# A change to a kernel

A Trainium2 kernel in raw Bass. Each change is traced through the code before it is run; then its result is given, and at the end why.

## The inputs

The reference program's inputs, by name, type and shape:

~~~text
L0_attn_x: float32 [8, 512, 128]
L0_attn_Wq: float32 [128, 1024]
L0_attn_Wk: float32 [128, 1024]
L0_attn_Wv: float32 [128, 1024]
L0_attn_pre_proj: float32 [16, 16]
L0_attn_post_proj: float32 [16, 16]
L0_attn_mem_k: float32 [16, 16, 64]
L0_attn_mem_v: float32 [16, 16, 64]
L0_attn_Wo: float32 [1024, 128]
L0_attn_bo: float32 [128]
L0_ffn_W1: float32 [8, 128, 256]
L0_ffn_b1: float32 [8, 256]
L0_ffn_W3: float32 [8, 128, 256]
L0_ffn_b3: float32 [8, 256]
L0_ffn_W2: float32 [8, 256, 128]
L0_ffn_b2: float32 [8, 128]
L0_ffn_Wg: float32 [128, 8]
L0_ffn_bg: float32 [8]
L0_ffn_Wf: float32 [128, 128]
L0_ffn_bf: float32 [128]
L1_attn_norm_w: float32 [128]
L1_attn_norm_b: float32 [128]
L1_attn_qkv_w: float32 [384, 128]
L1_attn_qkv_b: float32 [384]
L1_attn_proj_w: float32 [128, 128]
L1_attn_proj_b: float32 [128]
L1_ffn_Wr: float32 [128, 8]
L1_ffn_W1: float32 [8, 128, 512]
L1_ffn_b1: float32 [8, 512]
L1_ffn_W2: float32 [8, 512, 128]
L1_ffn_b2: float32 [8, 128]
~~~

## The kernel

This version passes the check below. Parts that the changes do not touch are left out, as marked.

~~~python
import itertools
from contextlib import ExitStack
import numpy as np
import concourse.bass as bass
from concourse import mybir
F32 = mybir.dt.float32
F32R = mybir.dt.float32r
U32 = mybir.dt.uint32
BF16 = mybir.dt.bfloat16
ALU = mybir.AluOpType
ACT = mybir.ActivationFunctionType
AX = mybir.AxisListType
P = 128
B, T, C = 8, 512, 128
NT = T // P
H, DH, NM = 16, 64, 16
HC = H * DH // P
NIT = H // 2
E0, HID0 = 8, 256
E1, HID1 = 8, 512
# ... lines 21 to 31 left out
UNITS = 2 * NT
# ... lines 33 to 43 left out
    def __init__(self, sem, per_row, preset=0):
        self.sem, self.per_row, self.preset = sem, per_row, preset
    def at(self, b, n):
        return b * self.per_row + (n + self.preset)
def build(nc, x, Wq, Wk, Wv, pre, post, mem_k, mem_v, Wo, bo, W1, b1, W3, b3, W2, b2, Wg, bg, Wf, bf,
          norm_w, norm_b, qkv_w, qkv_b, proj_w, proj_b, Wr, V1, c1, V2, c2, out, x0_slots, y0_slots, x_slots, y_slots):
    with ExitStack() as ctx:
# ... lines 51 to 57 left out
        tr = ps("tr", [P, 512])
        sa = ps("sa", [P, 512])
        mb = ps("mb", [P, 512])
# ... lines 61 to 64 left out
        bo_row = sb("bo_row", [1, 1, C])
        ones_row = sb("ones_row", [1, P])
# ... lines 67 to 75 left out
        wr = sb("wr", [P, E1])
# ... lines 77 to 79 left out
        before = sb("before", [P, P], BF16)
        ones_h = sb("ones_h", [P, P], BF16)
# ... lines 82 to 116 left out
        xn = xn_xn1[:, 0, :, :]
        xn1 = xn_xn1[:, 1, :, :]
        xnT = sb("xnT", [P, T])
# ... lines 120 to 128 left out
        wv = sb("wv", [P, NT, 2, C])
# ... lines 130 to 138 left out
        memT = sb("memT", [P, T])
        y0_pick = sb("y0_pick", [P, 2, NT, C])
        sg = sb("sg", [P, NT, C])
        xn1T = sb("xn1T", [P, T])
        lg1 = sb("lg1", [P, NT, E1])
# ... lines 144 to 146 left out
        pos = sb("pos", [P, NT, E1])
# ... lines 148 to 150 left out
        at = sb("at", [P, 4, PICKS])
# ... lines 152 to 157 left out
        def flat(a):
            return a[:, :, :].rearrange("p a n -> p (a n)")
# ... lines 160 to 243 left out
        def sig(name, per_row, preset=0):
            return Signal(sem(name), per_row, preset)
# ... lines 246 to 279 left out
        mem_kept = sig("mem_kept", NIT * UNITS, 4)
        g_ready = [sig("g0_ready", NIT), sig("g1_ready", NIT)]
        key_high = sig("key_high", NIT * 2)
        misc_ready = sig("misc_ready", NIT * 4)
        misc_free = sig("misc_free", NIT * 4)
        sc_ready = sig("sc_ready", NIT * UNITS)
        top_done = sig("top_done", NIT * UNITS)
        nmax_ready = sig("nmax_ready", NIT * UNITS)
        exp_done = sig("exp_done", NIT * UNITS)
        kept_ready = sig("kept_ready", NIT * UNITS, 4)
        rden_ready = sig("rden_ready", NIT * UNITS)
        attn_ready = sig("attn_ready", NIT * UNITS, 4)
        tr_ready = sig("tr_ready", NIT * UNITS, 4)
        attnT_ready = sig("attnT_ready", NIT * UNITS, 1)
        av_done = sig("av_done", NIT * UNITS, 4)
        xn_loaded = sig("xn_loaded", 16)
        xnT_ps = sig("xnT_ps", 1)
        xnT_ready = sig("xnT_ready", 1)
        x_high = sig("x_high", 1)
        x_low = sig("x_low", 1)
        memT_ps = sig("memT_ps", 2)
# ... lines 301 to 306 stand in the diff
        var_ready = sig("var_ready", 1)
        rstd_ready = sig("rstd_ready", 1)
        xn1_ready = sig("xn1_ready", 1)
        xn1_kept = sig("xn1_kept", 16)
        xn1T_ps = sig("xn1T_ps", 1)
        xn1T_ready = sig("xn1T_ready", 1)
        logit_ps = sig("logit_ps", 1)
        logit_ready = sig("logit_ready", 1)
        lg1_read = sig("lg1_read", 1)
# ... lines 316 to 359 left out
        mbs = [mb[:, :], bank(4)]
# ... lines 361 to 366 left out
        def keep_slot(a, u):
            return a[:, KEEP_AT[u % NT]:KEEP_AT[u % NT + 1]]
        def turn_slot(a, u):
            return a[:, TURN_AT[u % NT]:TURN_AT[u % NT + 1]]
        def entry(name, it):
            if name == "keys0":
                return 4 * it + 1 if it == 0 else 4 * it
            if name == "values1":
                return 4 * it + 5 if it < NIT - 1 else 4 * it + 4
            return 4 * it + {"keys1": 2, "values0": 3}[name]
        def misc_done(b, it, name):
            return misc_ready.sem, misc_ready.at(b, entry(name, it))
        def misc_left(b, it, name):
            return misc_free.sem, misc_free.at(b, entry(name, it))
# ... lines 381 to 384 left out
        def _(sp):
# ... lines 386 to 389 left out
            def heads_by_half(a, half):
                return a.rearrange("(c two) k -> two c k", two=2)[half:half + 1].to_broadcast([DH, HC, H])
# ... lines 392 to 406 left out
            for h in range(P // NM):
                sp.dma_start(pre_row[h * NM:(h + 1) * NM], pre.rearrange("(g h) k -> h g k", g=2)[h:h + 1].to_broadcast(
# ... lines 409 to 414 left out
            small = [(wf, Wf), (b2T, b2), (bf_b[:, :], row(bf).partition_broadcast(P)),
                     (bo_row[:, 0, :], row(bo)), (qkv_raw, qkv_w), (projT[:, :], proj_w),
# ... lines 417 to 419 left out
                     (wr[:, :], Wr), (c1c[:, :, :], c1)]
# ... lines 421 to 425 left out
            sp.dma_start(x0_slots.rearrange("(p r) c -> p (r c)", p=P).rearrange("p (k n) -> p k n", n=T),
                         flat(sg).unsqueeze(1).to_broadcast([P, SLOTS0 * C // P // T, T])).then_inc(slots0_cleared, 16)
# ... lines 428 to 433 left out
            for i, b_ in enumerate((b1, b3)):
                sp.dma_start(b13_b[:, :, i * HID0:(i + 1) * HID0],
                             b_.rearrange("(a e) n -> a e n", a=1).to_broadcast([P, E0, HID0])).then_inc(biases_in, 16)
            sp.dma_start(x1_all.rearrange("p b (t c) -> p (b t) c", c=C), x.rearrange("b (t p) c -> p (b t) c", p=P)
                         ).then_inc(x1_in, 16)
            sp.dma_start(x_slots.rearrange("(p r) c -> p (r c)", p=P).rearrange("p (k n) -> p k n", n=T),
                         flat(sg).unsqueeze(1).to_broadcast([P, SLOTS * C // P // T, T])).then_inc(slots_cleared, 16)
# ... lines 441 to 454 left out
            def keep_xn1(b):
                sp.wait_ge(xn1_ready.sem, xn1_ready.at(b - 1, 1))
                sp.dma_start(xn_all[:, bass.ds(b - 1, 1), :].rearrange("p o n -> p (o n)"), flat(xn1)
                             ).then_inc(xn1_kept.sem, 16)
            def next_xn(b):
                sp.wait_ge(xnT_ps.sem, xnT_ps.at(b, 1))
                sp.dma_start(flat(xn), xn_all[:, bass.ds(b + 1, 1), :].rearrange("p o n -> p (o n)")
                             ).then_inc(xn_loaded.sem, 16)
            sp.dma_start(flat(xn), xn_all[:, 0, :]).then_inc(xn_loaded.sem, 16)
# ... lines 464 to 497 left out
        def _(pool):
# ... lines 499 to 526 left out
            pool.memset(ones_row[:, :], 1.0).then_inc(consts, 1)
# ... lines 528 to 558 left out
            for d in range(DUOS0):
# ... lines 560 to 563 left out
                pool.tensor_tensor(hu0[d % 2].rearrange("p (j n) -> p j n", j=2), hb0[d % 2][:, :, 0:HID0],
                                   hb0[d % 2][:, :, HID0:2 * HID0], ALU.mult).then_inc(hu0_ready, 1)
# ... lines 566 to 579 left out
            def next_g(it, k):
                pool.tensor_copy(k_hl[:, :, k, 0:NM], g_hl[:, it % NIT, k, :, :]).then_inc(g_ready[k].sem, 1)
# ... lines 582 to 594 left out
            def picks(b):
                def each(a):
                    return a.unsqueeze(1).to_broadcast([P, 2, NT, E1])
# ... lines 598 to 600 left out
                pool.nop(nofuse=True)
# ... lines 602 to 605 left out
                yield
                pool.tensor_tensor(as_picks(0), pick[:, :, :, :], each(pr1[:, :, :]), ALU.mult)
                pool.tensor_tensor(as_picks(1), pick[:, :, :, :], each(pos[:, :, :]), ALU.mult)
                pool.tensor_tensor(picked[:, 2, :, :], pick[:, :, :, :].rearrange("p k t e -> p (k t) e"),
                                   e_base[:, :].unsqueeze(1).to_broadcast([P, PICKS, E1]), ALU.mult)
                yield
# ... lines 612 to 616 left out
                yield
                pool.drain()
                pool.tensor_scalar(at[:, 0, :], of_pick[:, 1, :], float(CAP - 1), b_base[:, 0:1], ALU.min, ALU.add)
                pool.tensor_scalar(at[:, 1, :], of_pick[:, 1, :], float(CAP) - 0.5, THROWN, ALU.is_ge, ALU.mult)
# ... lines 621 to 623 left out
                pool.nop(nofuse=True)
                pool.tensor_tensor(p_pick[:, bass.ds(b - 1, 1), :].rearrange("p o n -> p (o n)"), of_pick[:, 0, :], at[:, 2, :], ALU.mult)
                yield
# ... lines 627 to 632 left out
                yield
            def scatter(n):
                pool.indirect_dma_start(
                    out=x_slots, out_offset=bass.IndirectOffsetOnAxis(ap=put_at[:, n:n + 1], axis=0),
                    in_=xn1[:, n % NT, :], in_offset=None, bounds_check=SLOTS - 1, oob_is_err=False
# ... lines 638 to 641 left out
            def normalise(b, n, u):
                t = u % NT
                src, dst = keep_slot(kept, u), turn_slot(attn, u)
                it, head = divmod(u, UNITS)
                pool.wait_ge(rden_ready.sem, rden_ready.at(b, n))
                pool.wait_ge(tr_ready.sem, tr_ready.at(b, n - 4))
                pool.nop(nofuse=True)
                pool.tensor_scalar(dst, src[:, NM:NM + P * (t + 1)], rden[:, t:t + 1], 1.0, ALU.mult, ALU.mult
                                   ).then_inc(attn_ready.sem, 1)
                if u == 0:
                    pool.wait_ge(memT_ps.sem, memT_ps.at(b, 0))
                    pool.nop(nofuse=True)
                pool.tensor_scalar(attn_mem[:, t, 2 * (it % NIT) + head // NT, :], src[:, 0:NM],
                                   rden[:, t:t + 1], 1.0, ALU.mult, ALU.mult).then_inc(mem_kept.sem, 1)
            def row(b, tail, last=False):
                def norm(it, u):
                    v = it * UNITS + u
                    normalise(b, v + 1, v)
                def gather0(n):
                    pool.indirect_dma_start(
                        out=y0_pick[:, n // NT, n % NT, :], out_offset=None, in_=y0_slots,
                        in_offset=bass.IndirectOffsetOnAxis(ap=put0[:, n:n + 1], axis=0)).then_inc(y0_taken.sem, 16)
                routing = picks(b) if tail else None
                for it in range(NIT):
                    for u in range(UNITS):
                        if it or u or tail:
                            norm(it, u - 1)
                        if not tail and it + 1 < NIT and u in (2, 5):
                            split_m(it + 1, int(u == 5))
                        if last and 1 <= it <= 4 and u == 5:
# ... lines 672 to 674 left out
                        if u == 0:
                            pool.wait_ge(sc_ready.sem, sc_ready.at(b, it * UNITS))
                            pool.nop(nofuse=True)
                            next_g(it, 1)
                        if u == 4:
                            pool.wait_ge(sc_ready.sem, sc_ready.at(b, it * UNITS + 4))
                            pool.nop(nofuse=True)
# ... lines 682 to 688 stand in the diff
                        if 1 <= it <= 4 and u in (3, 6):
                            gather0(2 * (it - 1) + (u == 6))
                        if tail and it == 1 and u == 2:
                            root(b)
                        if tail and (it, u) in ((5, 5), (5, 6), (5, 7), (6, 0), (6, 1)):
                            next(routing)
                        if tail and (it, u) in SCATTER_AT:
# ... lines 696 to 699 left out
            row(B - 1, True, last=True)
# ... lines 701 to 724 left out
        def _(act):
            def copied(dst, src, stage, scale=1.0):
                act.wait_ge(su_pe, stage)
                act.activation(dst, src, ACT.Copy, scale=scale).then_inc(su_act, 1)
            def folds(first, dst):
                with act.Fori(0, 2) as i:
                    for j in range(2):
                        act.wait_ge(chunk_read.sem, (2 * HC) * i + ((first + j + 2) * HC))
                        act.activation(dst[:, bass.ds(4 * i + 2 * j, 2), :, :].rearrange("p a k c -> p (a k c)"),
                                       bank(j), ACT.Copy).then_inc(fold_copied.sem, 1)
            for r in range(B):
# ... lines 736 to 738 left out
                act.activation(xn0T[r % 2], (tr, sa)[r % 2][:, :], ACT.Copy).then_inc(xn0T_ready, 1)
# ... lines 740 to 745 left out
            for half in range(2):
                for j in range(4):
                    rows, at = slice(half * DH, (half + 1) * DH), (2 * j + half) * NM
                    ins = act.activation(mem_k_diag[rows, :, j, at:at + NM], mem_kT[rows, :, j, :], ACT.Copy)
# ... lines 750 to 756 left out
            for q, src in enumerate((mb[:, :], bank(4), bank(0), bank(1))):
                copied(w2f[:, 2 * q:2 * q + 2, :, :].rearrange("p e m c -> p (e m c)"), src, 4 + q, scale=0.5)
            for q, src in enumerate((bank(3), sa[:, :])):
                copied(b2f_b[:, 4 * q:4 * q + 4, :].rearrange("p e c -> p (e c)"), src, 8 + q)
            def high0(q):
# ... lines 762 to 764 left out
                act.activation(x0T_hl[q % 2][0], tr[:, :], ACT.Copy).then_inc(x0T_high, 1)
# ... lines 766 to 770 left out
            def turned0(d):
# ... lines 772 to 774 left out
                act.activation(hh0T[d % 2], sa[:, :], ACT.Copy).then_inc(hh0T_ready, 1)
            def y0_out(q):
# ... lines 777 to 779 left out
                act.activation(y0_sb[q % 2], mbs[q % 2], ACT.Copy).then_inc(y0_copied, 1)
# ... lines 781 to 788 left out
                if d >= 4 and d % 2 == 0:
                    y0_out(d // 2 - 2)
            def evacuate(b, it, name, dst):
                act.wait_ge(*misc_done(b, it, name))
# ... lines 793 to 799 stand in the diff
                act.activation(x_hl[:, 0, :], xnT[:, :], ACT.Copy).then_inc(x_high.sem, 1)
            def keys(b, it, k):
                evacuate(b, it, f"keys{k}", k_hl[:, 0, k, NM:KEYS]).then_inc(key_high.sem, 1)
            def exps(b, n, u):
                t = u % NT
                src, w = score_slot(u)
                act.wait_ge(nmax_ready.sem, nmax_ready.at(b, n))
                act.activation(keep_slot(ex, u), src, ACT.Exp, bias=nmax[:, t:t + 1]).then_inc(exp_done.sem, 1)
            def turned(b, n, u):
                t = u % NT
                act.wait_ge(tr_ready.sem, tr_ready.at(b, n))
                act.wait_ge(av_done.sem, av_done.at(b, n - 4))
# ... lines 812 to 835 stand in the diff
                    turned(b, -2, -3)
                keys(b, 0, 0)
                if tail:
                    turned(b, -1, -2)
# ... lines 840 to 868 stand in the diff
            with act.Fori(1, B - 1) as b:
                row(b, True)
            row(B - 1, True, last=True)
            for u in (-3, -2, -1):
                turned(B, u + 1, u)
            for _ in row_tail(B):
                pass
            def high(e):
# ... lines 877 to 879 left out
                act.activation(xT_hl[e % 2][0][:, 0:T], tr[:, :], ACT.Copy)
                act.activation(xT_hl[e % 2][0][:, T:ROWS_E], sa[:, 0:P], ACT.Copy).then_inc(xT_ready.sem, 1)
# ... lines 882 to 893 left out
            def hnorm(r):
                act.wait_ge(hn_ready.sem, r + 1)
                act.wait_ge(hT_ps.sem, r + 1)
                act.activation(hnT[r % 2], bank(0), ACT.Copy).then_inc(hT_ready.sem, 1)
            hnorm(0)
            for r in range(B + 1):
                if r < B:
# ... lines 901 to 903 left out
                    act.activation(cw[:, r % 2, :], tr[:, 0:C], ACT.Exp, bias=cmax[:, r % 2:r % 2 + 1], scale=float(1.0 / np.sqrt(T))
# ... lines 905 to 910 left out
                if r < B:
                    act.wait_ge(cwT_ps.sem, r + 1)
                    act.activation(cwT[:, r % 2, :], sa[:, 0:C], ACT.Copy).then_inc(cwT_ready.sem, 1)
                    act.wait_ge(aT_ps.sem, r + 1)
                    act.activation(aT[r % 2], bank(2), ACT.Copy).then_inc(aT_ready.sem, 1)
        @block.vector
        def _(dve):
# ... lines 918 to 931 left out
            for t in range(BLOCKS):
# ... lines 933 to 935 left out
                ins = dve.tensor_scalar(xb, xb, mv[:, t, 0:1], rstd[:, t:t + 1], ALU.subtract, ALU.mult)
                if t % NT == NT - 1:
                    ins.then_inc(xn0_ready, 1)
            def top2(pr, lg, rank, red_, a, b_, ties, n, exps):
# ... lines 940 to 942 left out
                dve.tensor_tensor(lg, lg, red_.unsqueeze(2).to_broadcast([P, n, E0]), ALU.subtract).then_inc(exps[0], 1)
                dve.wait_ge(exps[1], exps[2])
# ... lines 945 to 948 left out
                dve.tensor_tensor(pr, pr, red_.unsqueeze(2).to_broadcast([P, n, E0]), ALU.mult)
                dve.drain()
                other = pr.unsqueeze(2).to_broadcast([P, n, E0, E0])
                own = pr.unsqueeze(3).to_broadcast([P, n, E0, E0])
# ... lines 953 to 1022 left out
            def scale_chunks(first, src, col):
                with dve.Fori(0, 2) as i:
                    for j in range(2):
                        for c in range(HC):
                            dve.wait_ge(chunk_read.sem, (2 * HC) * i + ((first + j) * HC + c + 1))
                            dve.nop(nofuse=True)
                            dve.tensor_tensor(scaled[:, c, :, :], src[:, c, :].unsqueeze(1).to_broadcast([P, 4, C]),
                                              col[:, c, bass.ds(8 * i + 4 * j, 4)].unsqueeze(2).to_broadcast([P, 4, C]),
                                              ALU.mult).then_inc(chunk_ready, 1)
# ... lines 1032 to 1035 left out
            for g in range(2):
                ins = dve.scalar_tensor_tensor(out=pre_mix[:, g, :, :], in0=pre_row[:, g, :].unsqueeze(2).to_broadcast([P, H, NM]),
                                               scalar=float(DH) ** -0.5,
                                               in1=same_slot.unsqueeze(1).to_broadcast([P, H, NM]), op0=ALU.mult, op1=ALU.mult)
# ... lines 1040 to 1045 left out
            dve.tensor_scalar(qkvT[:, :, :].rearrange("p a c -> p (a c)"), qkv_raw, norm_w_col, None, ALU.mult)
            dve.drain()
            for s in (mem_kept, kept_ready, attn_ready, tr_ready, attnT_ready, av_done):
# ... lines 1049 to 1051 left out
            def low0(q):
                dve.wait_ge(x0T_high, q + 1)
                dve.tensor_tensor(x0T_hl[q % 2][1], tr[:, :], x0T_hl[q % 2][0], ALU.subtract).then_inc(x0T_low, 1)
# ... lines 1055 to 1063 left out
            def silu0(d):
                dve.wait_ge(th0_ready, d + 1)
                dve.scalar_tensor_tensor(out=hh0[d % 2], in0=hh0[d % 2], scalar=1.0, in1=hu0[d % 2],
                                         op0=ALU.add, op1=ALU.mult).then_inc(hh0_ready, 1)
# ... lines 1068 to 1077 left out
            def x_lows(b):
                dve.wait_ge(x_high.sem, x_high.at(b, 1))
                dve.tensor_tensor(x_hl[:, 1, :], xnT[:, :], x_hl[:, 0, :], ALU.subtract).then_inc(x_low.sem, 1)
            def keys_low(b, it, k):
                dve.wait_ge(key_high.sem, key_high.at(b, 2 * it + k + 1))
                dve.nop(nofuse=True)
                dve.tensor_tensor(k_hl[:, 1, k, NM:KEYS], mb[:, :], k_hl[:, 0, k, NM:KEYS], ALU.subtract
                                  ).then_inc(misc_free.sem, 1)
            def top(b, n, u):
# ... lines 1087 to 1089 left out
                dve.nop(nofuse=True)
                dve.max(top8[:, t, :], src).then_inc(top_done.sem, 1)
                dve.wait_ge(top_done.sem, top_done.at(b, n))
                dve.tensor_scalar(nmax[:, t:t + 1], top8[:, t, 0:1], -1.0, None, ALU.mult
                                  ).then_inc(nmax_ready.sem, 1)
            def keep(b, n, u):
                t = u % NT
                src, w = score_slot(u)
                dve.wait_ge(exp_done.sem, exp_done.at(b, n))
                dve.wait_ge(mem_kept.sem, mem_kept.at(b, n - 4))
                dve.scalar_tensor_tensor(out=keep_slot(kept, u), in0=src, scalar=top8[:, t, 7:8],
                                         in1=keep_slot(ex, u), op0=ALU.is_ge, op1=ALU.mult,
                                         accum_out=den[:, t:t + 1]).then_inc(kept_ready.sem, 1)
                dve.wait_ge(kept_ready.sem, kept_ready.at(b, n))
                dve.reciprocal(rden[:, t:t + 1], den[:, t:t + 1]).then_inc(rden_ready.sem, 1)
            def row_tail(b):
                r = b - 1
                dve.wait_ge(y0_taken.sem, y0_taken.at(r, 16 * PICKS))
                for t in range(NT):
                    dve.scalar_tensor_tensor(out=facc[:, t, :], in0=y0_pick[:, 0, t, :], scalar=p0_pick[:, bass.ds(r, 1), t],
                                             in1=bf_b[:, :], op0=ALU.mult, op1=ALU.add)
                yield
                dve.drain()
                for t in range(NT):
                    ins = dve.scalar_tensor_tensor(out=facc[:, t, :], in0=y0_pick[:, 1, t, :],
                                                   scalar=p0_pick[:, bass.ds(r, 1), NT + t],
                                                   in1=facc[:, t, :], op0=ALU.mult, op1=ALU.add)
                ins.then_inc(z0_ready.sem, 1)
                yield
                dve.wait_ge(gate_tanh.sem, gate_tanh.at(r, 1))
# ... lines 1120 to 1129 stand in the diff
                dve.tensor_tensor(x1, flat(sg), x1, ALU.add)
                yield
                dve.drain()
                for t in range(NT):
                    dve.bn_stats(stats[:, t, :], x1_all[:, bass.ds(r, 1), t * C:(t + 1) * C].rearrange("p o n -> p (o n)"))
                yield
# ... lines 1136 to 1139 left out
                dve.tensor_scalar(veps[:, 0:NT], mv[:, 0:NT, 1], EPS, None, ALU.add).then_inc(var_ready.sem, 1)
                yield
                dve.wait_ge(rstd_ready.sem, rstd_ready.at(r, 1))
                for t in range(NT):
                    ins = dve.tensor_scalar(xn1[:, t, :], x1_all[:, bass.ds(r, 1), t * C:(t + 1) * C].rearrange("p o n -> p (o n)"),
# ... lines 1145 to 1154 stand in the diff
                                  ALU.subtract).then_inc(logit_ready.sem, 1)
                yield
                dve.wait_ge(gexp_done.sem, gexp_done.at(r, 1))
                dve.tensor_reduce(red[:, 0:NT], pr1[:, :, :], AX.X, ALU.add)
                dve.drain()
                dve.reciprocal(red[:, 0:NT], red[:, 0:NT])
                yield
                dve.drain()
                dve.tensor_tensor(pr1[:, :, :], pr1[:, :, :], red[:, 0:NT].unsqueeze(2).to_broadcast([P, NT, E1]), ALU.mult)
                yield
                dve.drain()
                other = pr1[:, :, :].unsqueeze(2).to_broadcast([P, NT, E1, E1])
                own = pr1[:, :, :].unsqueeze(3).to_broadcast([P, NT, E1, E1])
                dve.tensor_tensor(cmpa[:, :, :, :], other, own, ALU.is_gt)
                dve.tensor_tensor(cmpb[:, :, :, :], other, own, ALU.is_equal)
                yield
                dve.drain()
                dve.tensor_tensor(cmpb[:, :, :, :], cmpb[:, :, :, :],
                                  ties1[:, :, :].unsqueeze(1).to_broadcast([P, NT, E1, E1]), ALU.mult)
                yield
                dve.drain()
                dve.tensor_tensor(cmpa[:, :, :, :], cmpa[:, :, :, :], cmpb[:, :, :, :], ALU.add)
                yield
# ... lines 1178 to 1181 left out
                yield
                dve.wait_ge(scattered.sem, scattered.at(r, 16 * PICKS))
                dve.wait_ge(xn1_kept.sem, xn1_kept.at(r, 16))
                yield
            DVE_TAIL = {(0, 0): 1, (0, 1): 1, (0, 2): 1, (0, 3): 1, (0, 5): 1, (0, 7): 1, (1, 0): 1, (1, 3): 1,
                        (3, 3): 1, (3, 7): 1, (4, 0): 1, (4, 1): 1, (4, 2): 1, (4, 4): 1, (4, 6): 1, (7, 7): 1}
            def row(b, tail, last=False):
                rest = row_tail(b) if tail else None
                if tail:
                    keep(b, 0, -1)
                keys_low(b, 0, 0)
                for it in range(NIT):
                    for u in range(UNITS):
                        v = it * UNITS + u
# ... lines 1196 to 1207 stand in the diff
            dve.wait_ge(x1_in, 16)
            x_lows(0)
            row(0, False)
            with dve.Fori(1, B - 1) as b:
                row(b, True)
            row(B - 1, True, last=True)
            keep(B, 0, -1)
# ... lines 1215 to 1224 left out
            def low(e):
                dve.wait_ge(xT_ready.sem, e + 1)
                dve.tensor_tensor(xT_hl[e % 2][1][:, 0:T], tr[:, :], xT_hl[e % 2][0][:, 0:T], ALU.subtract)
                dve.tensor_tensor(xT_hl[e % 2][1][:, T:ROWS_E], sa[:, 0:P], xT_hl[e % 2][0][:, T:ROWS_E], ALU.subtract
# ... lines 1229 to 1235 left out
            def y_of(e):
# ... lines 1237 to 1240 left out
                dve.tensor_tensor(y_sb[e % 2][:, 0:NT, :], mbs[0].rearrange("p (s c) -> p s c", c=C),
                                  c2_e.to_broadcast([P, NT, C]), ALU.add)
                dve.tensor_tensor(y_sb[e % 2][:, NT:NS, :], mbs[1][:, 0:C].rearrange("p (s c) -> p s c", c=C),
                                  c2_e.to_broadcast([P, NS - NT, C]), ALU.add).then_inc(y_ready.sem, 1)
# ... lines 1245 to 1256 left out
            def hnorm(r):
# ... lines 1258 to 1260 left out
                for t in range(NT):
                    ins = dve.tensor_scalar(hn[r % 2][:, t, :], xn_all[:, r, t * C:(t + 1) * C], mv1[:, r, t, 0:1],
                                            rstd1[:, r, t:t + 1], ALU.subtract, ALU.mult)
# ... lines 1264 to 1266 left out
            for r in range(B + 1):
                last = r - 1
                if r < B:
                    dve.wait_ge(qk_ps.sem, r + 1)
                    for j in range(2):
                        ins = dve.tensor_tensor(
                            qk[r % 2][:, 2 * j:2 * j + 2, :, :].rearrange("p t a c -> p t (a c)"),
                            mbs[j].rearrange("p (t n) -> p t n", t=2),
                            qk_bias[:, :, :].rearrange("p a c -> p (a c)").unsqueeze(1).to_broadcast([P, 2, 2 * C]), ALU.add)
                    ins.then_inc(qk_ready.sem, 1)
                if r:
                    dve.wait_ge(proj_ps.sem, r)
                    dve.tensor_tensor(s1[last % 2], bank(3), s1[last % 2], ALU.add).then_inc(s1_ready.sem, 1)
                if r < B:
                    dve.wait_ge(cw_ps.sem, r + 1)
                    dve.tensor_reduce(cmax[:, r % 2:r % 2 + 1], tr[:, 0:C], AX.X, ALU.max)
                    dve.drain()
                    dve.tensor_scalar(cmax[:, r % 2:r % 2 + 1], cmax[:, r % 2:r % 2 + 1], float(-1.0 / np.sqrt(T)), None, ALU.mult
                                      ).then_inc(cmax_ready.sem, 1)
                    dve.tensor_tensor(s1[r % 2].rearrange("p (t c) -> p t c", t=NT), xn_all[:, r, :].rearrange("p (t c) -> p t c", t=NT),
                                      pb_b[:, :].unsqueeze(1).to_broadcast([P, NT, C]), ALU.add)
                if r + 1 < B:
                    hnorm(r + 1)
                if r:
                    got = y_pick[last % 3]
                    dve.wait_ge(taken[last % 3].sem, 16 * PICKS * (last // 3 + 1))
                    for t in range(NT):
                        dve.tensor_scalar(z[:, t * C:(t + 1) * C], got[:, 0, t, :], p_pick[:, last, t:t + 1], None, ALU.mult)
# ... lines 1295 to 1307 left out
                if r:
                    dve.wait_ge(z_tanh.sem, r)
                    dve.scalar_tensor_tensor(out=zg, in0=zg, scalar=1.0, in1=z, op0=ALU.add, op1=ALU.mult)
                    if last >= 2:
                        dve.wait_ge(stored[last % 2], 16 * (last // 2))
# ... lines 1313 to 1315 left out
                    dve.tensor_tensor(y_out[last % 2], zg, x1_all[:, last, :], ALU.add).then_inc(out_ready.sem, 1)
        @block.tensor
        def _(pe):
# ... lines 1319 to 1327 left out
            def turn(dst, src):
                for t in range(NT):
                    ins = pe.transpose(dst[:, t * P:(t + 1) * P], src[:, t * C:(t + 1) * C], ident[:, :])
                return ins
            pe.wait_ge(consts, 1)
            pe.wait_ge(loaded_v, 16 * N_V)
            for r in range(B + 1):
                if r < B:
# ... lines 1336 to 1338 left out
                    turn((tr, sa)[r % 2], xn_all[:, r, :]).then_inc(xn0T_ps, 1)
# ... lines 1340 to 1350 left out
            for t in range(BLOCKS):
                n = BLOCKS - t
                ins = pe.matmul(bank(2)[:, (t + 1) * E0:(BLOCKS + 1) * E0], ones_h[:, :],
                                chosen0[:, t:t + 1, :].to_broadcast([P, n, E0]), start=False, stop=(t == BLOCKS - 1),
                                skip_group_check=True)
# ... lines 1356 to 1379 left out
            for q, dst in enumerate((mb[:, :], bank(4), bank(0), bank(1))):
# ... lines 1381 to 1385 left out
            for q, dst in enumerate((bank(3), sa[:, :])):
                for j in range(4):
                    ins = pe.matmul(dst[:, j * C:(j + 1) * C], b2T[:, 4 * q + j:4 * q + j + 1].to_broadcast([P, P]), wf,
# ... lines 1389 to 1391 left out
            pe.matmul(bank(2)[:, 0:2 * C], norm_b_col.to_broadcast([P, P]), qkv_raw[:, 0:2 * C], start=True, stop=True)
# ... lines 1393 to 1396 left out
            def turned0(q):
# ... lines 1398 to 1400 left out
                turn(tr, xg0[q % 2].rearrange("p s c -> p (s c)")).then_inc(xg0_turned, 1)
# ... lines 1402 to 1416 left out
            def hh_turned0(d):
# ... lines 1418 to 1420 left out
                turn(sa, hh0[d % 2]).then_inc(hh0T_ps, 1)
# ... lines 1422 to 1445 left out
            def scores(b, n, u):
                t = u % NT
                it, k = u // UNITS, u % UNITS // NT
                dst, w = score_slot(u)
                if u % NT == 0:
                    pe.wait_ge(g_ready[k].sem, g_ready[k].at(b, it + 1))
                    pe.wait_ge(*misc_left(b, it, f"keys{k}"))
                pe.wait_ge(kept_ready.sem, kept_ready.at(b, n - 4))
                cut = w if w <= 512 else w - 256
                for lo, hi in ((0, cut), (cut, w)):
                    if lo == hi:
                        continue
                    for i, (a, m) in enumerate(PARTS):
                        pe.matmul(dst[:, lo:hi], x_hl[:, a, t * P:(t + 1) * P], k_hl[:, m, k, lo:hi],
# ... lines 1460 to 1469 stand in the diff
                ins.then_inc(tr_ready.sem, 1)
            def attend(b, n, u):
                t = u % NT
                k = u % UNITS // NT
                pe.wait_ge(attnT_ready.sem, attnT_ready.at(b, n))
                src = turn_slot(attnT, u)
                for j in range(t + 1):
                    ins = pe.matmul(sa[:, t * C:(t + 1) * C], src[:, j * P:(j + 1) * P], wv[:, j, k, :],
                                    start=False, stop=False, skip_group_check=True)
                ins.then_inc(av_done.sem, 1)
            def misc(b, it, name, guard, pieces):
                pe.wait_ge(*guard)
                for at, width, lhsT, rhs, start, stop in pieces:
                    ins = pe.matmul(mb[:, at:at + width], lhsT, rhs, start=start, stop=stop)
                ins.then_inc(misc_ready.sem, 1)
                return misc_left(b, it, name)
            def keys(b, it, k, guard, first):
                if first:
                    pe.wait_ge(mt_split, 2 * it + k + 1)
                return misc(b, it, f"keys{k}", guard, [(0, T, mt_hl[:, it, k, w, :], x_hl[:, m, :], i == 0, i == 2)
                                                       for i, (w, m) in enumerate(PARTS)])
            def values(b, it, k, guard):
                return misc(b, it, f"values{k}", guard, [(t * C, C, xnT[:, t * P:(t + 1) * P], n_all[:, it, k, :], True, True)
                                                         for t in range(NT)])
            def x_turned(b, guard):
                if guard is not None:
# ... lines 1496 to 1507 stand in the diff
            def mem_attend(b, g):
                pe.wait_ge(memT_ready.sem, memT_ready.at(b, g + 1))
                for t in range(NT):
                    ins = pe.matmul(sa[:, t * C:(t + 1) * C], memT[:, t * P:(t + 1) * P], r_all[:, g, :],
                                    start=False, stop=(g == 1), skip_group_check=True)
                return ins
            def xn1_turned(b, guard):
# ... lines 1515 to 1527 stand in the diff
                pe.wait_ge(*guard)
# ... lines 1529 to 1540 stand in the diff
                pe.wait_ge(x_low.sem, x_low.at(b, 1))
                guard = keys(b, 0, 0, guard, not tail)
                if tail:
                    turned(b, -1, -2)
                    attend(b, -2, -3)
# ... lines 1546 to 1567 stand in the diff
                                    turned(b, 0, -1)
                                    attend(b, -1, -2)
# ... lines 1570 to 1594 stand in the diff
            row(0, False)
            with pe.Fori(1, B - 1) as b:
                row(b, True)
            row(B - 1, True, last=True)
            for u in (-3, -2, -1):
# ... lines 1600 to 1606 stand in the diff
                pe.wait_ge(xg_loaded[e % 2], 16 * (e // 2 + 1))
                if e:
                    pe.wait_ge(xT_low.sem, e)
                for s in range(NS):
                    dst = tr[:, s * P:(s + 1) * P] if s < NT else sa[:, 0:P]
# ... lines 1612 to 1640 left out
            pe.wait_ge(*guard)
# ... lines 1642 to 1656 left out
            def hn_turned(r):
# ... lines 1658 to 1660 left out
                turn(bank(0), flat(hn[r % 2])).then_inc(hT_ps.sem, 1)
# ... lines 1662 to 1664 left out
            for r in range(B + 1):
# ... lines 1666 to 1683 left out
                if r < B:
# ... lines 1685 to 1687 left out
                    for t in range(NT):
                        ins = pe.matmul(tr[:, 0:C], qk[r % 2][:, t, 0, :], qk[r % 2][:, t, 1, :], start=(t == 0), stop=(t == NT - 1))
# ... lines 1690 to 1695 left out
                    pe.transpose(sa[:, 0:C], cw[:, r % 2, :], ident[:, :]).then_inc(cwT_ps.sem, 1)
# ... lines 1697 to 1732 left out
        args.append(nc.dram_tensor(name, (n, C), F32, kind="Internal").ap())
# ... lines 1734 to 1736 left out
~~~

## The check

Each version is built for the chip and then run in the instruction-level simulator with its race detector on. The run must end, and the outputs must be finite and agree with the reference within bounds. A version can fail by a data race, a semaphore race, a deadlock, NaN or inf, wrong values, a read of memory that it has not written, or a refusal by the build. The simulator fills memory that was never written with NaN and refuses most reads of bytes that still belong to an earlier tile.

## Change 1, to the kernel above

~~~diff
--- before.py
+++ after.py
@@ -301,6 +301,7 @@
         memT_ready = sig("memT_ready", 2)
         s0_ready = sig("s0_ready", 1)
         sa_read = sig("sa_read", 1)
+        s0_used = sig("s0_used", 1)
         y0_taken = sig("y0_taken", 16 * PICKS)
         z0_ready = sig("z0_ready", 1)
         gate_tanh = sig("gate_tanh", 1)
@@ -682,7 +683,7 @@
                             next_g(it + 1, 0)
                         if it == 0 and u == 7:
                             if tail:
-                                pool.wait_ge(z0_ready.sem, z0_ready.at(b - 1, 1))
+                                pool.wait_ge(s0_used.sem, s0_used.at(b - 1, 1))
                             pool.nop(nofuse=True)
                             pool.tensor_copy(put0[:, :], take0[:, bass.ds(b, 1), :].rearrange("p o n -> p (o n)"))
                             pool.drain()
@@ -793,7 +794,7 @@
                 return act.activation(dst, mb[:, :], ACT.Copy)
             def x_turned(b):
                 act.wait_ge(xnT_ps.sem, xnT_ps.at(b, 1))
-                act.activation(xnT[:, :], mb[:, :], ACT.Copy).then_inc(xnT_ready.sem, 1)
+                act.activation(xnT[:, :], tr[:, :], ACT.Copy).then_inc(xnT_ready.sem, 1)
             def x_highs(b):
                 act.wait_ge(xnT_ready.sem, xnT_ready.at(b, 1))
                 act.wait_ge(sc_ready.sem, sc_ready.at(b, 0))
@@ -812,24 +813,31 @@
                 act.activation(turn_slot(attnT, u), tr[:, 0:P * (t + 1)], ACT.Copy).then_inc(attnT_ready.sem, 1)
             def mem_turned(b, g):
                 act.wait_ge(memT_ps.sem, memT_ps.at(b, g + 1))
-                act.activation(memT[:, :], mb[:, :], ACT.Copy).then_inc(memT_ready.sem, 1)
+                act.activation(memT[:, :], tr[:, :], ACT.Copy).then_inc(memT_ready.sem, 1)
             def row_tail(b):
                 act.wait_ge(z0_ready.sem, z0_ready.at(b - 1, 1))
                 act.activation(sg[:, :, :], facc[:, :, :], ACT.Tanh, scale=0.5).then_inc(gate_tanh.sem, 1)
                 yield
                 mem_turned(b - 1, 1)
                 yield
+                act.wait_ge(s0_ready.sem, s0_ready.at(b - 1, 1))
+                act.activation(y0_pick[:, 0, :, :].rearrange("p t c -> p (t c)"), sa[:, :], ACT.Copy).then_inc(sa_read.sem, 1)
+                yield
                 act.wait_ge(xn1T_ps.sem, xn1T_ps.at(b - 1, 1))
-                act.activation(xn1T[:, :], mb[:, :], ACT.Copy).then_inc(xn1T_ready.sem, 1)
+                act.activation(xn1T[:, :], tr[:, :], ACT.Copy).then_inc(xn1T_ready.sem, 1)
+                yield
+                act.wait_ge(logit_ps.sem, logit_ps.at(b - 1, 1))
+                act.activation(lg1[:, :, :], tr[:, 0:NT * E1].rearrange("p (t e) -> p t e", t=NT), ACT.Copy
+                               ).then_inc(lg1_read.sem, 1)
                 yield
                 act.wait_ge(logit_ready.sem, logit_ready.at(b - 1, 1))
                 act.activation(pr1[:, :, :], lg1[:, :, :], ACT.Exp).then_inc(gexp_done.sem, 1)
                 yield
                 act.wait_ge(pos_ps.sem, pos_ps.at(b - 1, 1))
-                act.activation(pos[:, :, :].rearrange("p t e -> p (t e)"), mb[:, 0:NT * E1], ACT.Copy
+                act.activation(pos[:, :, :].rearrange("p t e -> p (t e)"), tr[:, 0:NT * E1], ACT.Copy
                                ).then_inc(pos_ready.sem, 1)
                 yield
-            ACT_TAIL = {(0, 1): 1, (0, 2): 1, (2, 2): 1, (3, 6): 1, (5, 2): 1}
+            ACT_TAIL = {(0, 0): 1, (0, 1): 1, (0, 2): 1, (2, 2): 1, (3, 2): 1, (3, 6): 1, (5, 2): 1}
             def row(b, tail, last=False):
                 rest = row_tail(b) if tail else None
                 if tail:
@@ -840,29 +848,29 @@
                 for it in range(NIT):
                     for u in range(UNITS):
                         v = it * UNITS + u
-                        if it == NIT - 1 and u == 7 and not last:
-                            x_highs(b + 1)
-                        exps(b, v + 1, v)
                         if it == 0 and u < 3:
                             if u == 0 and tail:
                                 turned(b, 0, -1)
                         else:
                             turned(b, v - 2, v - 3)
+                        if it == NIT - 1 and u == 7 and not last:
+                            x_highs(b + 1)
+                        exps(b, v + 1, v)
                         if u == 0:
                             keys(b, it, 1)
-                        if u == 1 or u == 6:
-                            k = int(u == 6)
+                        if u == 4 and it + 1 < NIT:
+                            keys(b, it + 1, 0)
+                        if u == 3 or (u == 7 and it + 1 < NIT) or (u == 4 and it == NIT - 1):
+                            k = int(u != 3)
                             act.wait_ge(av_done.sem, av_done.at(b, it * UNITS + (k - 1) * NT))
                             evacuate(b, it, f"values{k}", wv[:, :, k, :]).then_inc(misc_free.sem, 1)
-                            if it == NIT - 1 and u == 6 and not last:
-                                x_turned(b + 1)
-                        if u == 4 and it + 1 < NIT:
-                            keys(b, it + 1, 0)
-                        if it == 4 and u == 3:
-                            mem_turned(b, 0)
+                        if it == NIT - 1 and u == 5 and not last:
+                            x_turned(b + 1)
                         if tail:
                             for _ in range(ACT_TAIL.get((it, u), 0)):
                                 next(rest)
+                        if it == 4 and u == 2:
+                            mem_turned(b, 0)
             x_turned(0)
             x_highs(0)
             row(0, False)
@@ -1120,10 +1128,9 @@
                 dve.scalar_tensor_tensor(out=sg[:, :, :], in0=sg[:, :, :], scalar=1.0, in1=facc[:, :, :], op0=ALU.add, op1=ALU.mult)
                 yield
                 dve.drain()
-                dve.wait_ge(s0_ready.sem, s0_ready.at(r, 1))
-                dve.scalar_tensor_tensor(out=sg[:, :, :], in0=sg[:, :, :], scalar=0.5,
-                                         in1=sa[:, :].rearrange("p (t c) -> p t c", t=NT),
-                                         op0=ALU.mult, op1=ALU.mult).then_inc(sa_read.sem, 1)
+                dve.wait_ge(sa_read.sem, sa_read.at(r, 1))
+                dve.scalar_tensor_tensor(out=sg[:, :, :], in0=sg[:, :, :], scalar=0.5, in1=y0_pick[:, 0, :, :],
+                                         op0=ALU.mult, op1=ALU.mult).then_inc(s0_used.sem, 1)
                 yield
                 x1 = x1_all[:, bass.ds(r, 1), :].rearrange("p o n -> p (o n)")
                 dve.drain()
@@ -1145,10 +1152,7 @@
                                             mv[:, t, 0:1], rstd[:, t:t + 1], ALU.subtract, ALU.mult)
                 ins.then_inc(xn1_ready.sem, 1)
                 yield
-                dve.wait_ge(logit_ps.sem, logit_ps.at(r, 1))
-                dve.tensor_copy(lg1[:, :, :], mb[:, 0:NT * E1].rearrange("p (t e) -> p t e", t=NT)
-                                ).then_inc(lg1_read.sem, 1)
-                dve.drain()
+                dve.wait_ge(lg1_read.sem, lg1_read.at(r, 1))
                 dve.tensor_reduce(red[:, 0:NT], lg1[:, :, :], AX.X, ALU.max)
                 dve.drain()
                 dve.tensor_tensor(lg1[:, :, :], lg1[:, :, :], red[:, 0:NT].unsqueeze(2).to_broadcast([P, NT, E1]),
@@ -1196,12 +1200,12 @@
                         top(b, v + 1, v)
                         if it == NIT - 1 and u == 7 and not last:
                             x_lows(b + 1)
-                        if v:
-                            keep(b, v, v - 1)
                         if u == 1:
                             keys_low(b, it, 1)
                         if u == 5 and it + 1 < NIT:
                             keys_low(b, it + 1, 0)
+                        if v:
+                            keep(b, v, v - 1)
                         if tail:
                             for _ in range(DVE_TAIL.get((it, u), 0)):
                                 next(rest)
@@ -1460,10 +1464,10 @@
                                   start=(i == 0), stop=(i == 2 and hi < w), skip_group_check=True)
                 pe.matmul(dst[:, w - P:w], ident_h[:, :], causal[:, :], start=False, stop=True,
                           skip_group_check=True).then_inc(sc_ready.sem, 1)
-            def turned(b, n, u):
+            def turned(b, n, u, tr_left=None):
                 t = u % NT
                 pe.wait_ge(attn_ready.sem, attn_ready.at(b, n))
-                pe.wait_ge(attnT_ready.sem, attnT_ready.at(b, n - 1))
+                pe.wait_ge(*(tr_left or (attnT_ready.sem, attnT_ready.at(b, n - 1))))
                 src = turn_slot(attn, u)
                 for j in range(t + 1):
                     ins = pe.transpose(tr[:, j * P:(j + 1) * P], src[:, j * P:(j + 1) * P], ident[:, :])
@@ -1496,12 +1500,13 @@
                     pe.wait_ge(*guard)
                 pe.wait_ge(xn_loaded.sem, xn_loaded.at(b, 16))
                 pe.nop(nofuse=True)
-                turn(mb, flat(xn)).then_inc(xnT_ps.sem, 1)
+                turn(tr, flat(xn)).then_inc(xnT_ps.sem, 1)
+                return xnT_ready.sem, xnT_ready.at(b, 1)
             def mem_turned(b, g, guard):
                 pe.wait_ge(*guard)
                 pe.wait_ge(mem_kept.sem, mem_kept.at(b, NIT * UNITS * (g + 1) // 2))
                 for t in range(NT):
-                    ins = pe.transpose(mb[:, t * P:(t + 1) * P],
+                    ins = pe.transpose(tr[:, t * P:(t + 1) * P],
                                        attn_mem[:, t, 8 * g:8 * g + 8, :].rearrange("p h m -> p (h m)"), ident[:, :])
                 ins.then_inc(memT_ps.sem, 1)
                 return memT_ready.sem, memT_ready.at(b, g + 1)
@@ -1515,13 +1520,13 @@
                 pe.wait_ge(*guard)
                 pe.wait_ge(xn1_ready.sem, xn1_ready.at(b - 1, 1))
                 pe.nop(nofuse=True)
-                turn(mb, flat(xn1)).then_inc(xn1T_ps.sem, 1)
+                turn(tr, flat(xn1)).then_inc(xn1T_ps.sem, 1)
                 return xn1T_ready.sem, xn1T_ready.at(b - 1, 1)
             def logits(b, guard):
                 pe.wait_ge(*guard)
                 pe.wait_ge(xn1T_ready.sem, xn1T_ready.at(b - 1, 1))
                 for t in range(NT):
-                    ins = pe.matmul(mb[:, t * E1:(t + 1) * E1], xn1T[:, t * P:(t + 1) * P], wr[:, :], start=True, stop=True)
+                    ins = pe.matmul(tr[:, t * E1:(t + 1) * E1], xn1T[:, t * P:(t + 1) * P], wr[:, :], start=True, stop=True)
                 ins.then_inc(logit_ps.sem, 1)
                 return lg1_read.sem, lg1_read.at(b - 1, 1)
             def positions(b, guard):
@@ -1529,12 +1534,13 @@
                 pe.wait_ge(chosen_ready.sem, chosen_ready.at(b - 1, 1))
                 for t in range(NT):
                     for s in range(t + 1):
-                        ins = pe.matmul(mb[:, t * E1:(t + 1) * E1], before[:, :] if s == t else ones_h[:, :],
+                        ins = pe.matmul(tr[:, t * E1:(t + 1) * E1], before[:, :] if s == t else ones_h[:, :],
                                         chosen[:, s, :], start=(s == 0), stop=(s == t))
                 ins.then_inc(pos_ps.sem, 1)
                 return pos_ready.sem, pos_ready.at(b - 1, 1)
             def row(b, tail, last=False):
-                guard = (xnT_ready.sem, xnT_ready.at(b, 1))
+                guard = (misc_free.sem, misc_free.at(b, 0)) if tail else (xnT_ready.sem, xnT_ready.at(b, 1))
+                tr_left = None
                 if tail:
                     turned(b, -2, -3)
                     attend(b, -3, -4)
@@ -1546,22 +1552,11 @@
                 for it in range(NIT):
                     for u in range(UNITS):
                         v = it * UNITS + u
-                        if u == 6:
+                        scores(b, v + 1, v)
+                        if u == 3:
+                            guard = values(b, it, 0, guard)
+                        if u == 7 and it + 1 < NIT:
                             guard = values(b, it, 1, guard)
-                        if it == NIT - 1 and u == 7 and not last:
-                            x_turned(b + 1, guard)
-                        if tail and (it, u) == (2, 2):
-                            guard = xn1_turned(b, guard)
-                        if tail and (it, u) == (3, 2):
-                            guard = logits(b, guard)
-                        if tail and (it, u) == (5, 2):
-                            guard = positions(b, guard)
-                        if u == 3:
-                            if it == 0 and tail:
-                                mem_attend(b - 1, 1).then_inc(s0_ready.sem, 1)
-                            if it == 4:
-                                guard = mem_turned(b, 0, guard)
-                        scores(b, v + 1, v)
                         if it == 0 and u < 3:
                             if tail:
                                 if u == 0:
@@ -1570,25 +1565,37 @@
                                 if u == 1:
                                     attend(b, 0, -1)
                                 if u == 2:
-                                    guard = mem_turned(b - 1, 1, guard)
+                                    mem_attend(b - 1, 1).then_inc(s0_ready.sem, 1)
                         else:
-                            turned(b, v - 2, v - 3)
+                            turned(b, v - 2, v - 3, tr_left)
+                            tr_left = None
+                            if v == 4:
+                                if tail:
+                                    pe.wait_ge(sa_read.sem, sa_read.at(b - 1, 1))
+                                    pe.nop(nofuse=True)
+                                pe.matmul(sa[:, :], ones_row[:, :], bo_row[:, :, :].to_broadcast([1, NT, C]),
+                                          start=True, stop=False, skip_group_check=True)
                             if v >= 4:
                                 attend(b, v - 3, v - 4)
-                        if it == 0 and u == 3:
-                            if tail:
-                                pe.wait_ge(sa_read.sem, sa_read.at(b - 1, 1))
-                                pe.nop(nofuse=True)
-                            pe.matmul(sa[:, :], ones_row[:, :], bo_row[:, :, :].to_broadcast([1, NT, C]),
-                                      start=True, stop=False, skip_group_check=True)
                         if u == 0:
                             guard = keys(b, it, 1, guard, not tail)
-                        if u == 1:
-                            guard = values(b, it, 0, guard)
-                        if u == 4 and it + 1 < NIT:
-                            guard = keys(b, it + 1, 0, guard, not tail)
+                        if u == 4:
+                            guard = keys(b, it + 1, 0, guard, not tail) if it + 1 < NIT else values(b, it, 1, guard)
                         if it == 4 and u == 7:
                             mem_attend(b, 0)
+                        turned_by = (attnT_ready.sem, attnT_ready.at(b, v - 2))
+                        if tail and v == 1:
+                            tr_left = mem_turned(b - 1, 1, (attnT_ready.sem, attnT_ready.at(b, 0)))
+                        if it == 4 and u == 2:
+                            tr_left = mem_turned(b, 0, turned_by)
+                        if tail and (it, u) == (2, 2):
+                            tr_left = xn1_turned(b, turned_by)
+                        if tail and (it, u) == (3, 2):
+                            tr_left = logits(b, turned_by)
+                        if tail and (it, u) == (5, 2):
+                            tr_left = positions(b, turned_by)
+                        if it == NIT - 1 and u == 5 and not last:
+                            tr_left = x_turned(b + 1, turned_by)
             pe.wait_ge(y0_copied, GROUPS0)
             pe.wait_ge(hh0T_ready, DUOS0)
             x_turned(0, None)
@@ -1600,7 +1607,7 @@
                 turned(B, u + 1, u)
                 attend(B, u, u - 1)
             attend(B, 0, -1)
-            guard = mem_turned(B - 1, 1, misc_left(B - 1, NIT - 1, "values1"))
+            guard = mem_turned(B - 1, 1, (attnT_ready.sem, attnT_ready.at(B, 0)))
             mem_attend(B - 1, 1).then_inc(s0_ready.sem, 1)
             guard = positions(B, logits(B, xn1_turned(B, guard)))
             def turned_in(e):
~~~

### Trace

1. The diff in order:
   - `s0_used`: new semaphore, one increment per row.
   - Pool: the `put0` copy now waits for `s0_used` instead of `z0_ready`.
   - ACT `x_turned` and `mem_turned`: source is `tr` instead of `mb`.
   - ACT `row_tail`: copies `sa` to `y0_pick[:, 0]`, copies logits from `tr` to `lg1`, and takes `pos` from `tr`. `ACT_TAIL` has seven entries.
   - ACT `row`: `turned` moves before `exps`. `values0` goes from u=1 to u=3 and `values1` from u=6 to u=7 (u=4 in the last `it`). `x_turned` goes to (7,5) and `mem_turned` to (4,2).
   - DVE: gate product reads `y0_pick`, the `lg1` copy is gone, and `keep` comes after `keys_low`.
   - PE: transposes, logits and positions write `tr`. `turned` takes `tr_left`. `values`, `mem_turned` and the `bo_row` matmul move.

2. The `misc` numbering. `entry` gives keys0(0)=1, keys1(0)=2, values0(0)=3, keys0(1)=4, values1(0)=5, keys1(1)=6. PE now issues keys1 at u=0, values0 at u=3, keys0 of the next `it` at u=4, and values1 at u=7. In `it`=7 it issues 30, 31, then values1 at u=4 as 32, and `entry` gives 4*7+4=32. ACT evacuates in the same order. The counts agree.

3. Old contents of `wv` (WAR). `evacuate` waits for `av_done.at(b, it * UNITS + (k - 1) * NT)`. For k=0 that is n=8it-4, unit 8it-5, the last k=0 unit of the previous `it`. For k=1 it is n=8it, unit 8it-1. In `it`=7 at v=60 ACT waits for n=56, which PE issues at v=59. This direction is ordered and does not block.

4. New contents of `wv` (RAW): is the evacuated value ordered before the attend that reads it? PE's `attend` has one wait, `pe.wait_ge(attnT_ready.sem, attnT_ready.at(b, n))`, and reads `wv[:, j, k, :]`. At v=4 it is attend(b, 1, 0), so n=1, k=0, j=0. With preset 1, row 0 needs the semaphore at 2. ACT at v=3 goes to `turned(b, v - 2, v - 3)` = turned(b, 1, 0), which raises it from 1 to 2. Only then come exps(b, 4, 3) and, under `if u == 3 ...`, the copy from `mb` into `wv[:, :, 0, :]`. The increment stands before the write it used to follow. In the old order the copy was at u=1, two units earlier in ACT's queue.

5. Can another wait on PE before attend(b, 1, 0) carry the order? PE after scores(b,4,3) runs these:
   - `values(b, 0, 0, guard)` waits for keys1 to be left (`misc_free` 2).
   - turned(b,1,0) waits for attn 1 and attnT 0.
   - scores(b,5,4) waits for `g_ready[1]`, keys1 left (2 again), and `kept_ready` n=1.
   - turned(b,2,1) waits for `attn_ready` n=2 and `attnT_ready` n=1.
   - The `bo_row` matmul in row 0 has no wait.

   `attn_ready` n=2 comes from Pool, from `rden_ready` 2, from DVE `keep`, from `exp_done` 2, which ACT issued at v=1. All of these precede the values0 copy in ACT's stream. The wait for values0 left, `misc_free` 3, is the guard of `keys(b, it + 1, 0, guard, ...)` at u=4, which PE issues after the attend. Nothing closes the suspicion.

6. A middle trip, k=1, `it`=2. ACT at v=23 runs turned(b, 21, 20), then exps, then the values1 copy. PE at v=24 attends n=21, unit 20, k=1. Before it, scores(b,25,24) waits for keys0(3) left, entry 12, while values1(2) is entry 13. The copy is unordered again. The last `it`, k=1: the copy is at v=60, while turned(b,61,60) is at v=63, so only that case is ordered. The k=0 case at v=59 and v=60 fails as in step 4. The fault therefore repeats from row 0 on.

7. What the race touches: ACT writes the SBUF tile `wv` while PE reads it. The Trainium skill's architecture page says engines run in parallel and synchronise only through semaphores, so the place in each stream gives no cross-engine order. In row 0 the tile may also still hold its old contents for unit 0. By timing, ACT must first pass `nmax_ready` 4 and its exp, while PE needs only scores of unit 4 and attn 2. Either may win, but the missing order exists in both cases.

8. `tr` reuse, could it hang? At tail v=1 PE's mem_turned waits for attnT at (b,0), which ACT raises at v=0. ACT drains it at `ACT_TAIL` (0,1), PE mem_attend follows at v=2, the ACT `sa` copy is at (0,2), and PE's `sa_read` wait at v=4 is later. At v=3 `tr_left` is memT_ready g=1. At (7,5) PE waits for attnT n=59, which ACT raises at v=61 before x_turned; PE's turned(b,60,59) at v=62 waits for `xnT_ready`. No cycle appears.

9. Tail order. ACT tanh at (0,0) needs `z0_ready`, DVE's second tail item at (0,1). DVE gets there through top(b,2,1), keys_low of key1, and keep(b,1,0), whose exp and key copies ACT issued before the tail item. DVE's fourth item at (0,3) waits for `sa_read`, supplied at ACT (0,2). `lg1` is copied at (3,2), and DVE takes it at (3,3). All are met.

10. `y0_pick[:, 0]` overwritten by ACT: it follows the `z0_ready` wait, and that increment comes after the reads and a `dve.drain()`. Pool's next gathers come after `s0_used`, at u=7. This closes. The `bo_row` matmul starts the `sa` bank at v=4, after the `sa_read` wait and before attend(b,1,0), so the accumulation stays whole.

11. Weighing: steps 4 to 6 leave the read of `wv` by `attend` without any order after its copy, on every schedule, first at row 0, v=4. Finite wrong values could follow from it, but the race detector sees the unordered pair itself. No hang or build fault was found ahead of it. The forecast is a data race on `wv` between ACT's values evacuation and PE's attend.

Verdict before the run: it fails with a data race (chance of passing: 4 in 100).

### Result

The version failed with a data race.

~~~text
RaceCondition: Single-core race (core 0)
READ(wv) without proper synchronization with prior op WRITE(wv) which is Activation instruction #153, but this READ is only synchronized with Activation instructions through #151.
Prior Instruction I-4259 : ACT Activation wait:S[misc_ready]>=3 out=[dt.float32@wv_set:[[1024, 128], [256, 4], [1, 128]]] in=[dt.float32@mb_set:[[512, 128], [1, 512]], 0, 1, 0] func=ActivationFunctionType.Copy  update:S[misc_free]++1
Current Instruction I-14575 :  PE Matmult wait:S[attnT_ready]>=2 out=[dt.float32@sa_set:[[512, 128], [1, 128]]] in=[dt.float32@wv_set:[[1024, 128], [1, 128]], dt.float32@attnT_set:[[1280, 128], [1, 128]]] start_tensor_calc=False stop_tensor_calc=False tile_size=(128, 128) tile_position=(0, 0)  update:S[av_done]++1
~~~

## Trying a fix

Step 4 found it: I-4259 is the values0 copy into `wv` (`misc_ready` 3), I-14575 the first `attend` matmul (`attnT_ready` 2), covering Activation only through #151, not #153. `attend` must wait for `misc_left`; step 6's values1 needs it too, except in the last `it`.

~~~diff
--- before.py
+++ after.py
@@ -1476,4 +1476,6 @@
                 t = u % NT
                 k = u % UNITS // NT
+                if t == 0 and u >= 0:
+                    pe.wait_ge(*misc_left(b, u // UNITS, f"values{k}"))
                 pe.wait_ge(attnT_ready.sem, attnT_ready.at(b, n))
                 src = turn_slot(attnT, u)
~~~

Both copies increment `misc_free` (4*it+3 and 4*it+5), and PE now counts it before the first read of each half. ACT copies at v=3 and u=7 without needing that attend, so no cycle appears; the next key matmuls come after the wait, so no semaphore race does. Negative units have values1 at v=60 before `turned` of unit 60 and skip the wait. The remaining risk is a second fault in the `tr` handovers or left-out lines. Chance of passing: 84 in 100.

The patched version passed the check.

The pass confirms that `attend` with the wait on `misc_left` ends the race and brings no deadlock in the simulator; it was not run on a chip. It is a cure: PE gives up only starting a half's first `attend` before its copy is done. The k=1 wait had no run of its own. The forecast's "4*it+5" does not hold for `it`=7, where `entry` gives 4*7+4=32; that copy has no added wait.

## Why change 1 failed

The rule: a wait covers only what is ordered before the increments that it counts, which for increments on compute instructions is the earlier compute work of the engine that makes them and whatever that work had itself waited for. The Trainium skill's architecture page says that engines synchronise only through semaphores. In the passing kernel the copies at u=1 and u=6 stood before the `turned` of unit 0 (v=3) and unit 4 (v=7), so `attnT_ready` covered them. A chip would be harmed: PE can multiply stale `wv` (not run).

The trace in hindsight. Step 4 decided it: "The increment stands before the write it used to follow". Step 5 ruled out the other waits by count: `misc_free` 2, `attnT_ready` n=1, `attn_ready` n=2, `kept_ready` n=1. Both steps hold.

The first result settles the row 0 pair. The k=1 case of step 6 (entry 13 against 12) recounts correctly but was not reported. Its exception for the last `it` agrees with the pass, since the patched version adds no wait there. The absence of a hang, argued in steps 8 and 9, is supported by the patched version passing with those lines unchanged. Step 9 passes over DVE tail lines that are left out. No second fault showed.

To carry over. When an evacuation copy moves later in one engine's stream, check whether the consumer on another engine relied on a later increment of that stream to cover it. Compare the copy's new place with that increment for the first block of each half.
